# Moving the causal masks of the last attention pass's second half from GpSimd to VectorE, with a min-table in the freed pad tile and earlier row sends

A Trainium2 kernel in raw Bass, reviewed for correctness before it was run.

## The reference

~~~python
import numpy as np
import jax
import jax.numpy as jnp
def _softmax(x, axis=-1):
    return jax.nn.softmax(x, axis=axis)
def _gelu(x):
    return jax.nn.gelu(x, approximate=True)
def _silu(x):
    return jax.nn.silu(x)
def _sigmoid(x):
    return jax.nn.sigmoid(x)
def _layernorm(x, axis=-1, eps=1e-05):
    m = jnp.mean(x, axis=axis, keepdims=True)
    v = jnp.var(x, axis=axis, keepdims=True)
    return (x - m) / jnp.sqrt(v + eps)
def _scatter_add(tgt, idx, src, axis=0):
    return tgt.at[idx].add(src)
def _segment_sum(src, seg, n):
    return jax.ops.segment_sum(src, seg, n)
kernel_name = 'mk_adaln_d1_jaxref_r8_694864'
def setup_inputs(seed: int=0):
    np.random.seed(seed)
    _w = jnp.asarray
    def _L0_attn_setup():
        import jax, jax.numpy as jnp
        import numpy as np
        HIDDEN = 256
        NUM_HEADS = 16
        HEAD_DIM = HIDDEN // NUM_HEADS
        key = jax.random.key(seed)
        ks = jax.random.split(key, 5)
        B, S, H = (2, 256, HIDDEN)
        qkv_bound = float(np.sqrt(6.0 / (H + 3 * H)))
        out_bound = float(np.sqrt(6.0 / (H + H)))
        return {'x': jax.random.normal(ks[0], (B, S, H), dtype=jnp.float32), 'W_qkv': jax.random.uniform(ks[1], (3 * H, H), minval=-qkv_bound, maxval=qkv_bound, dtype=jnp.float32), 'b_qkv': jnp.zeros((3 * H,), dtype=jnp.float32), 'W_out': jax.random.uniform(ks[2], (H, H), minval=-out_bound, maxval=out_bound, dtype=jnp.float32), 'b_out': jnp.zeros((H,), dtype=jnp.float32)}
    _L0_attn_in = _L0_attn_setup()
    def _L0_ffn_setup():
        import jax, jax.numpy as jnp
        import numpy as np
        H = 256
        I = 176
        E = 16
        G = 4
        TOPK_GROUP = 2
        K = 4
        SI = 2 * I
        SCALE = 1.0
        NORM = True
        B, S = (4, 64)
        def _swiglu(h):
            g, u = jnp.split(h, 2, axis=-1)
            return jax.nn.silu(g) * u
        def _combine_weights(xt, gate_w):
            T = xt.shape[0]
            scores = jax.nn.softmax(xt @ gate_w.T, axis=-1)
            group_scores = scores.reshape(T, G, E // G).max(axis=-1)
            _, gidx = jax.lax.top_k(group_scores, TOPK_GROUP)
            gmask = jnp.zeros((T, G), bool).at[jnp.arange(T)[:, None], gidx].set(True)
            emask = jnp.repeat(gmask, E // G, axis=1)
            masked = jnp.where(emask, scores, 0.0)
            w, eidx = jax.lax.top_k(masked, K)
            if NORM:
                w = w / (w.sum(-1, keepdims=True) + 1e-20)
            w = w * SCALE
            return jnp.zeros((T, E), xt.dtype).at[jnp.arange(T)[:, None], eidx].add(w)
        key = jax.random.key(seed)
        ks = jax.random.split(key, 6)
        sc = lambda fan_in: 1.0 / np.sqrt(fan_in)
        return {'x': jax.random.normal(ks[0], (B, S, H), jnp.float32), 'gate_w': jax.random.normal(ks[1], (E, H), jnp.float32) * sc(H), 'expert_up_w': jax.random.normal(ks[2], (E, 2 * I, H), jnp.float32) * sc(H), 'expert_down_w': jax.random.normal(ks[3], (E, H, I), jnp.float32) * sc(I), 'shared_up_w': jax.random.normal(ks[4], (2 * SI, H), jnp.float32) * sc(H), 'shared_down_w': jax.random.normal(ks[5], (H, SI), jnp.float32) * sc(SI)}
    _L0_ffn_in = _L0_ffn_setup()
    _L0_c = _w((lambda *s: np.random.randn(*s).astype(np.float32) * 0.05)(2, 256))
    _L0_wmod = _w((lambda *s: np.random.randn(*s).astype(np.float32) * 0.05)(256, 6 * 256) * 256 ** (-0.5))
    _d = {'L0_attn_x': _L0_attn_in['x'], 'L0_attn_W_qkv': _L0_attn_in['W_qkv'], 'L0_attn_b_qkv': _L0_attn_in['b_qkv'], 'L0_attn_W_out': _L0_attn_in['W_out'], 'L0_attn_b_out': _L0_attn_in['b_out'], 'L0_ffn_gate_w': _L0_ffn_in['gate_w'], 'L0_ffn_expert_up_w': _L0_ffn_in['expert_up_w'], 'L0_ffn_expert_down_w': _L0_ffn_in['expert_down_w'], 'L0_ffn_shared_up_w': _L0_ffn_in['shared_up_w'], 'L0_ffn_shared_down_w': _L0_ffn_in['shared_down_w'], 'L0_c': _L0_c, 'L0_wmod': _L0_wmod}
    _x0 = _d['L0_attn_x']
    _d['L0_attn_x'] = jax.random.normal(jax.random.fold_in(jax.random.key(seed), 1), (2, 1024, 256), dtype=_x0.dtype)
    del _x0
    return _d
def reference(L0_attn_x, L0_attn_W_qkv, L0_attn_b_qkv, L0_attn_W_out, L0_attn_b_out, L0_ffn_gate_w, L0_ffn_expert_up_w, L0_ffn_expert_down_w, L0_ffn_shared_up_w, L0_ffn_shared_down_w, L0_c, L0_wmod):
    def _L0_attn_ref(x, W_qkv, b_qkv, W_out, b_out):
        import jax, jax.numpy as jnp
        import numpy as np
        HIDDEN = 256
        NUM_HEADS = 16
        HEAD_DIM = HIDDEN // NUM_HEADS
        B, S, H = x.shape
        qkv = x @ W_qkv.T + b_qkv
        q, k, v = jnp.split(qkv, 3, axis=-1)
        def to_heads(t):
            return t.reshape(B, S, NUM_HEADS, HEAD_DIM).transpose(0, 2, 1, 3)
        q, k, v = (to_heads(q), to_heads(k), to_heads(v))
        scale = HEAD_DIM ** (-0.5)
        scores = jnp.einsum('bnqd,bnkd->bnqk', q, k) * scale
        causal = jnp.triu(jnp.ones((S, S), dtype=bool), k=1)
        scores = jnp.where(causal, -jnp.inf, scores)
        attn = jax.nn.softmax(scores, axis=-1)
        out = jnp.einsum('bnqk,bnkd->bnqd', attn, v)
        out = out.transpose(0, 2, 1, 3).reshape(B, S, H)
        return out @ W_out.T + b_out
    def _L0_ffn_ref(x, gate_w, expert_up_w, expert_down_w, shared_up_w, shared_down_w):
        import jax, jax.numpy as jnp
        import numpy as np
        H = 256
        I = 176
        E = 16
        G = 4
        TOPK_GROUP = 2
        K = 4
        SI = 2 * I
        SCALE = 1.0
        NORM = True
        B, S = (4, 64)
        def _swiglu(h):
            g, u = jnp.split(h, 2, axis=-1)
            return jax.nn.silu(g) * u
        def _combine_weights(xt, gate_w):
            T = xt.shape[0]
            scores = jax.nn.softmax(xt @ gate_w.T, axis=-1)
            group_scores = scores.reshape(T, G, E // G).max(axis=-1)
            _, gidx = jax.lax.top_k(group_scores, TOPK_GROUP)
            gmask = jnp.zeros((T, G), bool).at[jnp.arange(T)[:, None], gidx].set(True)
            emask = jnp.repeat(gmask, E // G, axis=1)
            masked = jnp.where(emask, scores, 0.0)
            w, eidx = jax.lax.top_k(masked, K)
            if NORM:
                w = w / (w.sum(-1, keepdims=True) + 1e-20)
            w = w * SCALE
            return jnp.zeros((T, E), xt.dtype).at[jnp.arange(T)[:, None], eidx].add(w)
        Bq, Sq, _ = x.shape
        xt = x.reshape(-1, H)
        cw = _combine_weights(xt, gate_w)
        out = jnp.zeros_like(xt)
        for e in range(E):
            a = _swiglu(xt @ expert_up_w[e].T)
            out = out + cw[:, e:e + 1] * (a @ expert_down_w[e].T)
        out = out + _swiglu(xt @ shared_up_w.T) @ shared_down_w.T
        return out.reshape(Bq, Sq, H)
    x = L0_attn_x
    mod = (_silu(L0_c) @ L0_wmod).reshape(L0_c.shape[0], 6, 1, -1)
    sa, ca, ga, sb, cb, gb = (mod[:, 0], mod[:, 1], mod[:, 2], mod[:, 3], mod[:, 4], mod[:, 5])
    ga = (2 * (ga >= 0) - 1) * jnp.maximum(jnp.abs(ga), 0.25)
    gb = (2 * (gb >= 0) - 1) * jnp.maximum(jnp.abs(gb), 0.25)
    h = _layernorm(x, axis=-1) * (1 + ca) + sa
    x = x + ga * _L0_attn_ref(h, L0_attn_W_qkv, L0_attn_b_qkv, L0_attn_W_out, L0_attn_b_out)
    h = _layernorm(x, axis=-1) * (1 + cb) + sb
    x = x + gb * _L0_ffn_ref(h, L0_ffn_gate_w, L0_ffn_expert_up_w, L0_ffn_expert_down_w, L0_ffn_shared_up_w, L0_ffn_shared_down_w)
    return x
_drawn_inputs = setup_inputs
def setup_inputs(seed=0):
    import zlib
    import numpy as np
    out = dict(_drawn_inputs(seed))
    spreads = {'L0_attn_b_qkv': (0.0, 0.309), 'L0_attn_b_out': (0.0, 0.303)}
    factors = {'L0_attn_W_qkv': 2.676}
    for name, (base, spread) in spreads.items():
        noise = np.random.default_rng([zlib.crc32(name.encode()), seed]).standard_normal(out[name].shape)
        drawn = base * np.exp(spread * noise) if base else spread * noise
        out[name] = jnp.asarray(drawn.astype(out[name].dtype))
    for name, factor in factors.items():
        out[name] = (out[name] * factor).astype(out[name].dtype)
    return out
~~~

## The kernel before

This version passed the check below.

Parts that the change does not touch are left out, as marked.

~~~python
from contextlib import ExitStack
import concourse.bass as bass
from concourse import mybir
F32 = mybir.dt.float32
F32R = mybir.dt.float32r
BF16 = mybir.dt.bfloat16
F16 = mybir.dt.float16
I32 = mybir.dt.int32
U32 = mybir.dt.uint32
ALU = mybir.AluOpType
ACT = mybir.ActivationFunctionType
AX = mybir.AxisListType
P = 128
B, S, H = 2, 1024, 256
NH, HD = 16, 16
T = B * S
KH = H // P
NT = T // P
CH = 512
NC = T // CH
TPC = CH // P
HG = 4
NG = NH // HG
NIT = B * NG
KT = S // P
EPS = 1e-5
SCALE = float(HD) ** -0.5
NEG = -1.0e30
TWO_ONES = 1.0 + 0x3F80 / 2.0 ** 23
NE, EI = 16, 176
NGR, TOPG, TOPK = 4, 2, 4
EPG = NE // NGR
SI = 2 * EI
TAIL = EI - P
UPW = KH * 2 * EI
HIW = UPW + H
EW = 2 * HIW + H
RAW = HIW + H
NSH = 2
FEATS = [min(P, SI - f * P) for f in range(-(-SI // P))]
FC = len(FEATS)
SUP = 2 * SI
SHW = KH * SUP + FC * H
assert SHW == EW
SHALF = SHW // NSH
NW = NSH + NE
NB = T * TOPK // P + NE - 1
IDX_LOAD = 4
META = 3 * TOPK
ROWW = H + META
STR = T + P
SPARE = NB - T * TOPK // P
XROWS = NE * STR + SPARE * P
SUMS = 4
ZROWS = SUMS * (T + P)
SLOTS_PADDED = NE + SPARE + 1
assert SLOTS_PADDED % SUMS == 0
SLOT_ROWS = 17
assert SLOT_ROWS * P == STR
MAGIC = float(3 * 2 ** 22)
SLOTS = 3
LAST_SLOT = (NIT - 1) % SLOTS
N_PARTS = 3
NROW = 4
PART_RUNS = ((0, 3, 0, 0), (3, 2, 0, 1), (5, 1, 0, 2))
NPR = sum(n for _, n, _, _ in PART_RUNS) * HD
NAUG = NPR + 3
STAGE_DMAS = S // CH * 2 * len(PART_RUNS)
PART_DMAS = 2
def part_at(m, a):
    return a if m < KH else N_PARTS - 1 - a
assert sorted((q + i, N_PARTS - 1 - k - i) for _, n, q, k in PART_RUNS for i in range(n)) == [
    (a, b) for a in range(N_PARTS) for b in range(N_PARTS - a)]
ROWS = [(i, True, 0, (i + 1) * P) for i in range(TPC)]
for _i in range(TPC, KT):
    ROWS += [(_i, False, 0, CH), (_i, True, CH, (_i + 1) * P - CH)]
STEPS = [(qc, kt) for qc in range(S // CH) for kt in range(TPC * (qc + 1))]
NS = len(STEPS)
UNITS = len(ROWS) * HG
HEADS = NS * HG
EXP = 2
RING = 3
assert UNITS % RING == 0 and HEADS % RING == 0
assert len(ROWS) == NS
def on_diagonal(s):
    qc, kt = STEPS[s]
    return kt >= TPC * qc
EXTRA = 120
PRODUCTS_AFTER = HG - 1
def masked_before(s):
    return sum(HG // 2 for t in range(s) if on_diagonal(t))
NMASK = masked_before(NS)
def interleave():
    unit_cost = [w + 200 for _, _, _, w in ROWS for _ in range(HG)]
    head_cost = [CH - max(0, kt - TPC * qc) * P + EXTRA for qc, kt in STEPS for _ in range(HG)]
    order, u, units, heads = [], 0, 0, 0
    for p in range(HEADS):
        s = p // HG
        order.append(("scores", p))
        heads += head_cost[p]
        while u < UNITS and units * sum(head_cost) < heads * sum(unit_cost):
            order.append(("unit", u))
            units += unit_cost[u]
            u += 1
            if u == HG * TPC:
                order.append(("parts", 0))
        if p % HG == PRODUCTS_AFTER:
            order.append(("products", s - 1))
# ... lines 109 to 117 left out
    assert u == UNITS and order.index(("parts", 0)) < order.index(("max", 0))
    return order
ORDER = interleave()
M_ORDER = (0, 2, 1, 3)
QK_RING = 3
HIGH_AT, ROUND_AT = (1, 2, 4, 6), (3, 5, 7, 8)
ROW_BLOCKS = tuple(KH * r + k for r in (3, 4, 5, 2) for k in range(KH))
IDLE_FIRST = 12
DIAG_UNITS = TPC * HG
PER_V2, PER_QK3, PER_V3 = 4, 3, 2
assert DIAG_UNITS == TPC * PER_V2 and UNITS == DIAG_UNITS + 4 * KH * PER_QK3 + TPC * PER_V3
LN_STEPS = 2 * TPC + 2
LN2_STEPS = 2 * TPC
LATE_PE = {
# ... lines 132 to 137 left out
POST_PE = {
# ... lines 139 to 142 left out
IDLE_PE = {13: 10, 19: 4}
LATE_ACT = {
# ... lines 145 to 150 left out
POST_ACT = {
# ... lines 152 to 154 left out
PRE = NSH + 9
NPRE = NW - PRE
EARLY_RAW = {1: (11, 12), 2: (13,), 3: (14,), 4: (15, 16), 5: (17,)}
EARLY_STORES = {1: (11,), 2: (12,), 3: (13, 14), 4: (15, 16), 5: (17,)}
PRE_POOL = {(1, 7): [11], (2, 7): [12], (3, 5): [13], (3, 6): [14], (4, 4): [15], (4, 5): [16], (5, 7): [17]}
RAW_IN, HIGH_MADE, TAIL_MADE, LOW_MADE = 16, 17, 18, 19
WORDS_OUT, WORDS_IN = LOW_MADE + 48, LOW_MADE + 48 + 16
LATE_POOL = {
    (0, 4): [("setup",)], (3, 4): [("const",)], (0, 5): [("pads",)],
    **{(1 + i // 4, 4 + i % 4): [("bias", i)] for i in range(8)},
    (5, 0): [("root", 0)], (6, 0): [("root", 1)], (7, 9): [("root", 2)],
    (5, 4): [("rows", 0, 0)], (5, 5): [("rows", 0, 1)], (5, 6): [("rows", 0, 2)], (5, 7): [("rows", 0, 3)],
    (6, 4): [("rows", 1, 0)], (6, 5): [("rows", 1, 1)], (6, 6): [("rows", 1, 2)], (6, 7): [("rows", 1, 3)],
    (6, 11): [("send", 0, 0, 1)], (7, 0): [("send", 0, 1, 2)], (7, 1): [("send", 0, 2, 3)], (7, 2): [("send", 0, 3, 4)],
    (7, 3): [("send", 0, 4, 5)], (7, 4): [("send", 0, 5, 8)], (7, 5): [("send", 0, 8, 11)], (7, 6): [("send", 0, 11, 14)],
    (7, 7): [("send", 0, 14, 16)], (7, 8): [("send", 1, 0, 1)],
}
POST_POOL = {
    -1: [("send", 1, 1, 16)], 1: [("send", 2, 0, 2), ("root", 3), ("send", 2, 2, 16)], 9: [("send", 3, 0, 16)],
}
SEL_DONE, PLACED, POS_DONE, ROUTE_STEPS = 24, 31, 33, 33
UNIT_DVE = {
    (4, 22): [("res", 0, 0)], (4, 34): [("res", 0, 1)], **{(4, 36 + t): [("stats", 0, t)] for t in range(TPC)},
    **{(4, 41 + t): [("aggr", 0, t)] for t in range(TPC)}, (5, 24): [("res", 1, 0)],
    (5, 34): [("res", 1, 1)], **{(5, 36 + t): [("stats", 1, t)] for t in range(TPC)},
    **{(5, 41 + t): [("aggr", 1, t)] for t in range(TPC)}, (6, 1): [("soft", 0)],
    **{(6, 5 + i): [("route", 0, 1 + i, 2 + i)] for i in range(23)},
    **{(6, 28 + i): [("route", 0, SEL_DONE + i, SEL_DONE + 1 + i)] for i in range(7)},
    (6, 38): [("route", 0, PLACED, PLACED + 1)], (6, 40): [("route", 0, PLACED + 1, POS_DONE)],
    (6, 47): [("soft", 1)],
}
LATE_DVE = {
    (7, 0): [("route", 1, 1, 12)], (7, 1): [("route", 1, 12, 24)], (7, 2): [("lo", 0), ("lo", 1)], (7, 3): [("lo", 2)],
    (7, 4): [("route", 1, SEL_DONE, POS_DONE)], (7, 6): [("ta", 2, 0), ("ta", 2, 1)], (7, 7): [("res", 2, 0)],
# ... lines 189 to 191 left out
POST_DVE = {
# ... lines 193 to 199 left out
LATE_SUMS = {7: (5, 6), 12: (10, 11)}
EARLY_LOADS = {6: (3, 4, 5), 7: (6,)}
POST_SP = {
# ... lines 203 to 205 left out
LAST_OUT = 5
WORK_BANK = {"ta": None, "h": None, "pj": None, "lg": 0, "px": 1, "cnt": 0, "tab": 1}
def bank_uses():
# ... lines 209 to 212 left out
    def work(piece, early):
        if piece[0] not in WORK_BANK:
            return
        fixed = 2 if piece in (("lg", 2), ("px", 2)) else WORK_BANK[piece[0]]
        book(piece, "t" if early else piece[2] if fixed is None else fixed)
    book(("max", 0, 0), "t")
    for n in range(NIT):
        for what, i in ORDER:
            if what == "max" and (i == 1 or n < NIT - 1):
# ... lines 222 to 234 left out
USE = bank_uses()
S_ORDER = [("u", 0, 0), ("u", 0, 1), ("u", 0, 2), ("u", 1, 0), ("u", 1, 1), ("d", 0, 0), ("d", 0, 1), ("u", 1, 2), ("u", 2, 0),
# ... lines 237 to 240 left out
SN = len(S_ORDER)
AHR = 5
GRING, GLATE, YRING = 12, 4, 4
IWRING = 16
PLACE = [0, 1, 2, 3, 4, 5, 6, 13, 16, 17, 7, 14, 15, 8, 9, 10, 11, 12]
assert sorted(PLACE) == list(range(NW))
PLACE_STEPS = ((5, 6.0), (6, 2.0), (8, -11.0), (9, 6.0), (11, -8.0))
assert all(PLACE[NSH + e] == NSH + e + sum(d for first, d in PLACE_STEPS if e >= first) for e in range(NE))
BLOCK_DVE = {1: [("lo", 10)]}
BLOCK_SP = {3: [("final", 11), ("final", 12), ("final", 13)], 7: [("final", 14), ("final", 15), ("final", 16), ("final", 17)]}
for _table, _lead in ((BLOCK_DVE, 5), (BLOCK_SP, NSH + 1)):
    assert all(_s <= _p[1] - _lead for _s in _table for _p in _table[_s])
MIN_NEEDED = T * TOPK // P
assert MIN_NEEDED % YRING == 0
COUNT_AT = 8
PE_PAIRS, DVE_PAIRS = (1, 2, 4, 6, 7), (0, 3, 5)
LAST_PAIR = NT // 2 - 1
assert LAST_PAIR in PE_PAIRS and sorted(PE_PAIRS + DVE_PAIRS) == list(range(NT // 2))
END_ORDER = (0, 3, 1, 2, 5, 4, 6, 7)
assert END_ORDER[-1] == LAST_PAIR and all(
    tuple(k for k in END_ORDER if k in pairs) == pairs for pairs in (PE_PAIRS, DVE_PAIRS))
ADD_STEPS = 4
Z_PARTS = 2
SP_LOAD, SP_AHEAD = 4, 6
TOT_STEPS, COUNT_STEPS, N_FCONST, PADS_MADE = 13, 4, 11, 5
def program(nc, x, wqk, bqk, wv, bv, wout, bout, cT, wmod, wgate, wsh, wexp, qkd, modrows, hTd, xd, padd, zd, wd, out):
    with ExitStack() as ctx:
        def sem(name):
            return ctx.enter_context(nc.semaphore(name))
# ... lines 270 to 280 left out
        KEEP, ROWSZ, ATT, OUTSZ, EARLY = 18560, 7168, 110592, 28672, 47872
        BASE = 16512
        keep = Area(BASE, KEEP)
        X = keep.put("X", [P, NT, H], F32)
# ... lines 285 to 293 left out
        MP = keep.put("MP", [P, 3, HG, TPC], BF16)
        MT = [keep.put(f"MT{i}", [3 * HG * TPC, P], BF16) for i in range(2)]
        R = keep.put("R", [P, TPC, HG], F32)
# ... lines 297 to 304 left out
        TQ = rows.put("TQ", [P, NT], F32)
        EBR = rows.put("EBR", [P, NB], F32)
        dg = rows.put("dg", [P, 2, NB + 1], F16)
        YIX = rows.put("YIX", [P, NB], U32)
        IW = rows.put("IW", [P, IWRING, 2], F32)
        RK = rows.put("RK", [P, TPC, TOPK], F32)
# ... lines 311 to 325 left out
        AP = outs.put("AP", [P, 2, 3, 4, CH], BF16)
        PT = [AP[:, i] for i in range(2)]
        A = AP[:, :, :, :, :].rearrange("p i a m c -> p (i a m c)").bitcast(F32)[:, 0:NIT * CH].rearrange(
# ... lines 329 to 331 left out
        OT = [outs.put(f"OT{i}", [P, CH], F32) for i in range(2)]
# ... lines 333 to 349 left out
        MCOL = NROW * KH * B
        MC = raw[:, KH * 3 * H:KH * 3 * H + MCOL]
        MCg = [raw[:, KH * 3 * H + (1 + i) * MCOL:KH * 3 * H + (1 + i) * MCOL + MCOL // 2].rearrange(
            "p (m b) -> p m b", b=B) for i in range(3)]
        MCT = raw[0:MCOL, KH * 3 * H + 4 * MCOL:KH * 3 * H + 4 * MCOL + P]
        xn = [Pr[i][:, :, :].rearrange("p a (t h) -> p (a t) h", h=H) for i in range(2)]
        Fq = [Pr[2 + m // 2][:, m % 2, :] for m in range(4)]
        W = nc.alloc_sbuf_tensor_at("W", [P, NW, EW], F32R, offset=att0)
# ... lines 358 to 361 left out
        SX, XH = [None, None], [None, None]
# ... lines 363 to 372 left out
        AT = under.put("AT", [P, KH, CH], F32)
# ... lines 374 to 377 left out
        PADZ = under.put("PADZ", [P, H], F32)
        Z = nc.alloc_sbuf_tensor_at("Z", [P, SUMS, NT, H], F32, offset=att0 + NSH * EW * 4)
        assert NSH * EW + SUMS * NT * H <= PLACE[NW - 1] * EW
        late = Area(att0 + NW * EW * 4, early0 + EARLY - att0 - NW * EW * 4)
        PRE_AT = late.at
        SA, SH = [], []
# ... lines 384 to 386 left out
        GROW = -(-ROWW * 4 // 32) * 32
        assert (GRING - GLATE) * GROW <= EW * 4
        G = [late.put(f"G{i}", [P, ROWW], F32) if i < GLATE else
# ... lines 390 to 399 left out
        Y = [Yall[:, i, :] for i in range(YRING)]
        hot = late.put("hot", [P, TPC, TOPK, NE], F16)
        PROD = late.put("PROD", [P, NE * NE], F32)
# ... lines 403 to 424 left out
        SEL = late.put("SEL", [P, NT, NE], F16)
# ... lines 426 to 430 left out
        PADM = nc.alloc_sbuf_tensor_at("PADM", [P, SLOTS_PADDED, META], F32, offset=Y0_AT)
        assert SLOTS_PADDED * META <= YRING * H
        allb = [ctx.enter_context(nc.psum_tensor(f"bank{i}", [P, CH], F32))[:, :] for i in range(8)]
# ... lines 434 to 532 left out
        G_FROM = [0] * GLATE + [16 * n for n in turns] + [16 * STAGE_DMAS * n for n in turns] + [48 * turns[0], 48 * turns[1]]
# ... lines 534 to 551 left out
        W_DMAS = 3
        ONES_MADE = 6
        N_CONST = ONES_MADE + 16 * SLOTS
# ... lines 555 to 566 left out
        TAB_STEPS = 2 + 2 * len(PLACE_STEPS)
        assert SUMS * Z_PARTS <= PRE
        Z_IN = 16 + RAW_IN
# ... lines 570 to 592 left out
        def pad_experts(queue, which, lo, hi):
            queue.wait_ge(prow_ready, 1)
            queue.wait_ge(pad_kept, 16 * 4)
            _, first = nc.values_load_multi_w_load_instructions(
                prow[0:1, lo:hi], engines=(which,), min_val=0, max_val=NE * STR - P,
# ... lines 598 to 620 left out
        EARLY_ROWS = 2
# ... lines 622 to 635 left out
        def _(sp):
# ... lines 637 to 650 left out
            sp.dma_start(Wo[:, :, :], wout).then_inc(w_in, 16)
            sp.dma_start(Bo[:, :], bout.rearrange("(a n) -> a n", a=1).broadcast_to([P, H])).then_inc(w_in, 16)
            def write_parts(c):
                for i in range(4):
# ... lines 655 to 679 left out
            def load_turned(c):
                if c < 2:
                    sp.wait_ge(e_ps, (NIT - 1) * HEADS)
                    sp.wait_ge(pv_done, (NIT - 1) * NS)
                else:
                    sp.wait_ge(s_ps, FC * (c - 1))
                sp.wait_ge(hT_out[c], 32)
                sp.dma_start(SX[c % 2][:, :, :], hTd[c].rearrange("p (k n) -> p k n", k=KH)).then_inc(sx_in[c % 2], 16)
            def keep_pads():
                sp.wait_ge(pad_made, PADS_MADE)
                zeros = PADZ[:, :].unsqueeze(1)
                sp.dma_start(padd.rearrange("e p w -> p e w")[:, :, 0:H],
                             zeros.broadcast_to([P, NE, H])).then_inc(pad_kept, 16)
                sp.dma_start(padd.rearrange("e p w -> p e w")[:, :, H:ROWW], PADM[:, 0:NE, :]).then_inc(pad_kept, 16)
                spare = xd[NE * STR:XROWS, :].rearrange("(e p) w -> p e w", p=P)
                sp.dma_start(spare[:, :, 0:H], zeros.broadcast_to([P, SPARE, H])).then_inc(pad_kept, 16)
                sp.dma_start(spare[:, :, H:ROWW], PADM[:, NE:NE + SPARE, :]).then_inc(pad_kept, 16)
            def place_free(k):
                if PLACE[k] in (7, 8):
# ... lines 699 to 705 left out
                if PLACE[k] in (14, 15):
                    sp.wait_ge(aT_ps, KH * NC)
                    for c in (1, 3):
                        sp.wait_ge(xs_out[c], 16 * TPC * TOPK)
                    sp.wait_ge(oT_ps, 2 * NIT)
                if PLACE[k] in (16, 17):
                    sp.wait_ge(logit_ps, NC)
                    sp.wait_ge(hT_out[NC - 1], 32)
            def load_words(k):
                if k == 0:
                    sp.wait_ge(staged_v[LAST_SLOT], 16 * (1 + (NIT - 1) // SLOTS))
                if k in (3, 6):
                    sp.wait_ge(e_ps, (5 + k // 3) * HEADS)
                    sp.wait_ge(pv_done, (5 + k // 3) * NS)
                place_free(k)
                raw, words = (Wshraw[k], wsh[:, k * SHALF:(k + 1) * SHALF]) if k < NSH else (Wraw[PLACE[k]], wexp[k - NSH])
                sp.dma_start(raw[:, :], words).then_inc(w_raw[k], 16)
            def load_raw(k):
                if k in (PRE, PRE + 1):
                    sp.wait_ge(pad_kept, 16 * 4)
                else:
                    sp.wait_ge(w_raw[k - 2], WORDS_OUT)
# ... lines 728 to 738 left out
            def body(n, at, first, last):
                if n == -1:
                    sp.wait_ge(const_done, ONES_MADE)
                    for i in range(SLOTS):
                        first = 0 if i else 1
                        sp.dma_start(Ks[i][NPR:NAUG, first:HG, :],
                                     Ks[0][NPR:NAUG, 0:1, :].broadcast_to([NAUG - NPR, HG - first, S])).then_inc(const_done, 16)
                    write_tile(0, 0)
                    write_tile(0, 1)
# ... lines 748 to 767 left out
                    sp.dma_start(gate[:, :, :], modrows[:, 3 * H:4 * H].rearrange(
                        "(a b) h -> a b h", a=1).broadcast_to([P, B, H])).then_inc(modrow_out, 16)
                    sp.wait_ge(bank_read["t"], USE[("max", 0, 0)][1] + 1)
                    aug(sp, 0, 0)
# ... lines 772 to 776 left out
                    for i, dst in enumerate((SBr, CBr, GBr)):
                        sp.dma_start(dst[:, :, :], modrows[:, i * H:(i + 1) * H].rearrange(
                            "(a b) h -> a b h", a=1).broadcast_to([P, B, H])).then_inc(modrow_in, 16)
                    return
                slot = at(0)[0]
# ... lines 782 to 787 left out
                if n + SLOTS - 1 < NIT:
                    sp.wait_ge(e_ps, n * HEADS + 1)
                    sp.wait_ge(pv_done, n * NS + 1)
                    stage(n + (SLOTS - 1), (slot + SLOTS - 1) % SLOTS)
# ... lines 792 to 809 left out
            def load_block(b):
# ... lines 811 to 827 left out
                if b == GLATE:
                    sp.wait_ge(s_down, 2 * NC)
                sp.wait_ge(w_lo, NSH + min(b, PRE - NSH - 1) + 1)
                if PRE <= b + NSH < NW:
                    sp.wait_ge(w_raw[b + NSH], WORDS_IN)
# ... lines 833 to 853 left out
            for r in range(SUMS):
                least = MIN_NEEDED if r == SUMS - 1 else NE - SUMS + 1 + r
                sends = [sp.value_load(zwait[:, r * YRING + i:r * YRING + i + 1], min_val=16 * -(-(least - i) // YRING),
                                       max_val=16 * -(-(NB - i) // YRING)) for i in range(YRING)]
                for i in range(YRING):
# ... lines 859 to 874 left out
        def _(pool):
            nc.gpsimd.memset(ident[:, :], 0.0).then_inc(ident_done, 1)
            pool.wait_ge(ident_done, 1)
            nc.gpsimd.affine_select(out=ident[:, :], in_=ident[:, :], compare_op=ALU.not_equal, fill=1.0,
                                    base=0, pattern=[[-1, P]], channel_multiplier=1).then_inc(ident_done, 1)
            nc.gpsimd.memset(mask[:, :], 0.0).then_inc(const_done, 1)
            nc.gpsimd.memset(Vall[:, :, :, :, HD:HD + 1], 1.0).then_inc(const_done, 1)
# ... lines 882 to 885 left out
            nc.gpsimd.affine_select(out=mask[:, :], in_=mask[:, :], compare_op=ALU.is_ge, fill=NEG,
                                    base=0, pattern=[[-1, P]], channel_multiplier=1).then_inc(const_done, 1)
            pool.wait_ge(const_done, 5)
            pool.wait_ge(xn_ready, TPC)
# ... lines 890 to 894 left out
            nc.gpsimd.tensor_tensor(Wvl[:, :, :], Wv, Wvh[:, :, :].bitcast(F32), ALU.subtract).then_inc(wsplit_lo, 1)
            nc.gpsimd.tensor_copy(Bvb[:, :, :], Bvc[:, :].unsqueeze(2).broadcast_to([P, KH, P])).then_inc(wsplit_lo, 1)
            pool.wait_ge(parts_done[0], 4 * (S // CH))
            tiles = 4 * (NC - S // CH)
# ... lines 899 to 922 left out
            def add_bias(i):
# ... lines 924 to 928 left out
                t, b = X[:, 2 * i:2 * i + 2, :], i // (NT // 2 // B)
                nc.gpsimd.tensor_tensor(t, t, gbias[:, b, :].unsqueeze(1).broadcast_to([P, 2, H]),
                                        ALU.add).then_inc(xg_ready, 1)
            def constants():
                nc.gpsimd.iota(iota16[:, :], pattern=[[1, NE]], base=0, channel_multiplier=0,
                               allow_small_or_imprecise_dtypes=True).then_inc(fconst, 1)
                nc.gpsimd.iota(estr[:, :], pattern=[[STR, NE]], base=0, channel_multiplier=0,
                               allow_small_or_imprecise_dtypes=True).then_inc(fconst, 1)
                nc.gpsimd.iota(TQ[:, :], pattern=[[1, NT]], base=0, channel_multiplier=NT,
                               allow_small_or_imprecise_dtypes=True).then_inc(fconst, 1)
                nc.gpsimd.iota(part[:, :], pattern=[[0, 1]], base=0, channel_multiplier=1,
                               allow_small_or_imprecise_dtypes=True).then_inc(fconst, 1)
                nc.gpsimd.memset(ones[:, :], 1.0).then_inc(fconst, 1)
# ... lines 942 to 948 left out
                pool.wait_ge(fconst, 8)
                nc.gpsimd.affine_select(out=tri[:, :], in_=tri[:, :], compare_op=ALU.is_ge, fill=0.0,
                                        base=-1, pattern=[[1, P]], channel_multiplier=-1).then_inc(fconst, 1)
                nc.gpsimd.affine_select(out=lowg[:, :, :], in_=lowg[:, :, :], compare_op=ALU.is_ge, fill=1.0,
                                        base=0, pattern=[[-1, NGR], [1, NGR]], channel_multiplier=0).then_inc(fconst, 1)
                nc.gpsimd.affine_select(out=lowincl[:, :, :], in_=lowincl[:, :, :], compare_op=ALU.is_ge, fill=0.0,
                                        base=0, pattern=[[1, NE], [-1, NE]], channel_multiplier=0).then_inc(fconst, 1)
            def make_pads():
                nc.gpsimd.memset(PADZ[:, :], 0.0).then_inc(pad_made, 1)
                nc.gpsimd.memset(PADM[:, :, :], -1.0).then_inc(pad_made, 1)
                pool.wait_ge(pad_made, 2)
                nc.gpsimd.iota(PADM[:, 0:NE, 0:1], pattern=[[1, NE], [0, 1]], base=0, channel_multiplier=0,
                               allow_small_or_imprecise_dtypes=True).then_inc(pad_made, 1)
                nc.gpsimd.memset(PADM[:, NE:SLOTS_PADDED, 0:1], NE - 1.0).then_inc(pad_made, 1)
                nc.gpsimd.iota(PADM[:, :, TOPK:TOPK + 1].rearrange("p (a b) m -> p a b m", b=SUMS),
                               pattern=[[0, SLOTS_PADDED // SUMS], [P, SUMS], [0, 1]], base=SUMS * T,
                               channel_multiplier=1, allow_small_or_imprecise_dtypes=True).then_inc(pad_made, 1)
            def root(c):
                pool.wait_ge(ln2_step, LN2_STEPS * (c + 1))
                if c == 0:
                    nc.gpsimd.memset(rvar2[:, TPC:2 * TPC], -0.5)
                nc.gpsimd.tensor_scalar(rvar2[:, 0:TPC], mv2[:, :, 1], EPS, None, ALU.add).then_inc(rstd2_done, 1)
                pool.wait_ge(rstd2_done, 2 * c + 1)
                nc.gpsimd.tensor_tensor(rstd2[:, :], rvar2[:, 0:TPC], rvar2[:, TPC:2 * TPC], ALU.pow).then_inc(rstd2_done, 1)
            def make_rows(c, t):
                n, b = c * TPC + t, c // (S // CH)
                rows_waits(pool, c, t)
                nc.gpsimd.tensor_scalar(chosen(c)[:, t, 0:H], X[:, n, :], mv2[:, t, 0:1], rstd2[:, t:t + 1],
                                        ALU.subtract, ALU.mult).then_inc(h_step, 1)
                pool.wait_ge(h_step, 2 * n + 1)
                nc.gpsimd.tensor_tensor(chosen(c)[:, t, 0:H], chosen(c)[:, t, 0:H], CBr[:, b, :], ALU.mult).then_inc(h_step, 1)
                pool.wait_ge(h_step, 2 * n + 2)
                nc.gpsimd.tensor_tensor(chosen(c)[:, t, 0:H], chosen(c)[:, t, 0:H], SBr[:, b, :], ALU.add).then_inc(h_rows, 1)
# ... lines 982 to 1005 left out
            def work(piece):
                what = piece[0]
                if what == "setup":
                    setup()
                if what == "bias":
                    add_bias(piece[1])
                if what == "const":
                    constants()
                if what == "root":
                    root(piece[1])
                if what == "rows":
                    make_rows(piece[1], piece[2])
                if what == "send":
                    send_rows(piece[1], piece[2], piece[3])
                if what == "pads":
                    make_pads()
            def body(n, at, first, last):
                if n == -1:
                    return
                for s in range(NS):
                    if on_diagonal(s):
                        for pair in range(HG // 2):
                            k = masked_before(s) + pair
                            pool.wait_ge(exp_done, n * (EXP * HEADS) + EXP * (HG * s + 2 * pair + 2))
                            nc.gpsimd.tensor_tensor(tick[:, k:k + 1], ident[:, 0:1], ident[:, 0:1], ALU.mult)
                            v = Pr[(2 * s + pair) % 4][:, :, 0:P]
                            nc.gpsimd.affine_select(out=v, in_=v, compare_op=ALU.is_ge, fill=0.0, base=0,
                                                    pattern=[[0, 2], [1, P]], channel_multiplier=-1).then_inc(masked, 1)
                    for piece in LATE_POOL.get((n, s), ()):
                        work(piece)
                    for k in PRE_POOL.get((n, s), ()):
                        split_item(k)
            attention(body)
            for s in range(-1, SN):
                for piece in POST_POOL.get(s, ()):
                    work(piece)
# ... lines 1042 to 1054 left out
        def _(act):
# ... lines 1056 to 1168 left out
            def rows_high(c):
                act.wait_ge(sx_in[c % 2], 16 * (c // 2 + 1))
                if c == 1:
                    act.wait_ge(pv_done, NIT * NS)
                if c >= 2:
                    act.wait_ge(s_ps, FC * (c - 1))
# ... lines 1175 to 1189 left out
            def body(n, at, first, last):
# ... lines 1191 to 1196 left out
                for s in range(NS):
                    qc, kt = STEPS[s]
                    w = CH - (max(0, kt - TPC * qc)) * P
                    for j in range(HG):
                        p = HG * s + j
                        act.wait_ge(e_ps, n * HEADS + (p + 1))
                        if j == 0 and not (n == 0 and s < 2):
                            act.wait_ge(pv_done, n * NS + (s - 1))
                        nc.scalar.activation(Pr[(2 * s + j // 2) % 4][:, j % 2, 0:w], ebank[p % RING][:, 0:w],
                                             ACT.Exp, scale=SCALE).then_inc(exp_done, EXP)
                        if j == 1:
                            for piece in LATE_ACT.get((n, s), ()):
# ... lines 1209 to 1215 left out
            def s_gates(c, f):
# ... lines 1217 to 1220 left out
                else:
                    act.wait_ge(pv_done, NIT * NS)
                nc.scalar.activation(s_gate[i % 2][0:n, :], s_up[i % 2][0][0:n, :], ACT.Silu).then_inc(s_silu, 1)
            def s_round(c, f):
# ... lines 1225 to 1269 left out
        def _(dve):
# ... lines 1271 to 1328 left out
            def row_columns():
# ... lines 1330 to 1334 left out
                nc.vector.tensor_scalar(dst[:, one:two], ps[:, one:two], 1.0, None, ALU.add).then_inc(modrow_step, 1)
                nc.vector.tensor_scalar(MCg[0], ps[:, two:four], 0.0, 2.0, ALU.is_ge, ALU.mult).then_inc(modrow_step, 1)
                nc.vector.tensor_scalar(MCg[1], ps[:, two:four], -1.0, 0.25, ALU.mult, ALU.max).then_inc(modrow_step, 1)
                dve.wait_ge(modrow_step, 4)
# ... lines 1339 to 1400 left out
            def max_copy(n, half, prior):
                dve.wait_ge(mpT_ps, n * 2 + (half + 1))
                if prior is not None:
                    dve.wait_ge(aug_in[prior[0]][half], prior[1] * 48 + 48)
                nc.vector.tensor_copy(MT[half][:, :], tb.bitcast(BF16)[0:3 * HG * TPC, 0:P]).then_inc(bank_read["t"], 1)
            def normalise(o):
                n, qc = o // 2, o % 2
                ps = tb.rearrange("p (t j d) -> p t j d", t=TPC, j=HG)
                dve.wait_ge(oT_ps, o + 1)
                if o == 0:
                    for c in range(2):
                        dve.wait_ge(parts_out[c], 16 * 4 * PART_DMAS * B)
                nc.vector.reciprocal(R[:, :, :], ps[:, :, :, HD]).then_inc(rec_done, 1)
                dve.wait_ge(rec_done, o + 1)
                dst = A[:, qc, :, n:n + 1, :].rearrange("p t a (j d) -> p (t a) j d", j=HG)
                nc.vector.tensor_tensor(dst, ps[:, :, :, 0:HD], R[:, :, :].unsqueeze(3).broadcast_to([P, TPC, HG, HD]),
                                        ALU.mult).then_inc(bank_read["t"], 1)
            def residual(c, i):
                if c == 0 and i == 0:
                    dve.wait_ge(xg_ready, NT // 2)
                t = X[:, c * TPC + 2 * i:c * TPC + 2 * i + 2, :]
                dve.wait_ge(y1_ps, 2 * c + i + 1)
                nc.vector.tensor_tensor(t, t, bank_of(("pj", c, i)).rearrange("p (t h) -> p t h", h=H),
                                        ALU.add).then_inc(read_of(("pj", c, i)), 1)
            def statistics(c, t):
                if t == 0:
                    was_read(dve, ("pj", c, 0))
                    was_read(dve, ("pj", c, 1))
                    if c:
                        dve.wait_ge(h_rows, TPC * c)
                nc.vector.bn_stats(stats2[:, t, :], X[:, c * TPC + t, :]).then_inc(ln2_step, 1)
            def averages(c, t):
                if t == 0:
# ... lines 1434 to 1446 left out
            def soften(c):
# ... lines 1448 to 1454 left out
                dve.wait_ge(route_step, c * ROUTE_STEPS + 1)
                nc.vector.tensor_tensor(rt["logit"][:, :, :], logits, rt["max"][:, :].unsqueeze(2).broadcast_to([P, TPC, NE]),
                                        ALU.subtract).then_inc(read_of(("lg", c)), 1)
            def route(c, lo, hi):
                did = [1]
                cols = slice(c * TPC, (c + 1) * TPC)
                EF = chosen(c)[:, :, H:H + TOPK]
# ... lines 1462 to 1520 left out
            def totals():
# ... lines 1522 to 1533 left out
                pv = PROD[:, :].rearrange("p (e k) -> p e k", e=NE)
                tt(pv, nblk[:, :].unsqueeze(1).broadcast_to([P, NE, NE]), lowincl[:, :, :], ALU.mult).then_inc(tot_step, 1)
                ts(gap[:, :], nblk[:, :], -1.0, float(SLOT_ROWS), ALU.mult, ALU.add).then_inc(tot_step, 1)
                after(4)
# ... lines 1538 to 1544 left out
                red(rsum[:, :], cgap[:, :], AX.X, ALU.add).then_inc(tot_step, 1)
                ts(eclip[:, :], ecol[:, :], NE - 1.0, None, ALU.min).then_inc(tot_step, 1)
                after(10)
                tt(rcol[:, :], rsum[:, :], part[:, :], ALU.add).then_inc(tot_step, 1)
# ... lines 1549 to 1563 left out
            def block_tables():
# ... lines 1565 to 1570 left out
                for i, (first, d) in enumerate(PLACE_STEPS):
                    if i > 1:
                        dve.wait_ge(tab_ready, 2 * i + 1)
                    nc.vector.tensor_scalar(by if i else moved, experts, float(first), d, ALU.is_ge, ALU.mult).then_inc(tab_ready, 1)
                    if i:
                        dve.wait_ge(tab_ready, 2 * i + 2)
                        nc.vector.tensor_tensor(moved, moved, by, ALU.add).then_inc(tab_ready, 1)
                dve.wait_ge(tab_ready, TAB_STEPS - 1)
                nc.vector.scalar_tensor_tensor(out=ebt[0:1, :], in0=experts, scalar=NE - 1.0, in1=moved,
                                               op0=ALU.min, op1=ALU.add).then_inc(tab_ready, 1)
            def rows_low(c):
                dve.wait_ge(sx_high, c + 1)
# ... lines 1583 to 1611 left out
            def body(n, at, first, last):
                if n == -1:
# ... lines 1614 to 1621 left out
                            row_maximum(0, u)
                    max_parts(0, 0)
                    last_v = UNITS - TPC * PER_V3
                    for u in range(DIAG_UNITS, last_v):
                        row_maximum(0, u)
                        if u == DIAG_UNITS + 2 * KH * PER_QK3 - 1:
                            max_copy(0, 0, None)
                    for v in range(2):
                        for u in range(last_v + 2 * PER_V3 * v, last_v + 2 * PER_V3 * (v + 1)):
                            row_maximum(0, u)
                    return
                max_parts(n, 1)
                if last:
                    max_copy(n, 1, at(-1))
                    for s in range(NS):
                        if s == 3:
                            normalise(n * 2 - 1)
                        if s == LAST_OUT:
                            normalise(n * 2)
                        for piece in LATE_DVE.get((n, s), ()):
                            work(piece)
                    return
                for what, i in ORDER:
                    if what == "unit":
                        row_maximum(n + 1, i)
                        for piece in UNIT_DVE.get((n, i), ()):
                            work(piece)
                    if what == "parts":
                        max_parts(n + 1, 0)
                    if what == "max" and i == 1:
                        max_copy(n, 1, None if n == 0 else at(-1))
# ... lines 1653 to 1671 left out
            def s_add(c, i):
# ... lines 1673 to 1676 left out
                if n >= 2:
                    dve.wait_ge(x_add, n - 1)
                nc.vector.tensor_tensor(y, s_out[i].rearrange("p (t h) -> p t h", t=2), GBr[:, c // (S // CH), :].unsqueeze(1)
                                        .broadcast_to([P, 2, H]), ALU.mult).then_inc(s_gated, 1)
                dve.wait_ge(s_gated, n + 1)
                t = X[:, 2 * n:2 * n + 2, :]
# ... lines 1683 to 1762 left out
        def _(pe):
# ... lines 1764 to 1880 left out
            def products(n, slot, s):
# ... lines 1882 to 1884 left out
                if on_diagonal(s):
                    pe.wait_ge(masked, n * NMASK + masked_before(s + 1))
                else:
                    pe.wait_ge(exp_done, n * (EXP * HEADS) + EXP * HG * (s + 1))
                if kt == 0 and (n or qc):
                    pe.wait_ge(ot_ready, n * 2 + qc)
# ... lines 1891 to 1895 left out
            def scores(n, slot, turn, p):
# ... lines 1897 to 1901 left out
                if n or p >= RING:
                    pe.wait_ge(exp_done, n * (EXP * HEADS) + EXP * (p - RING + 1))
                nc.tensor.matmul(ebank[p % RING][:, 0:CH - q0], Ks[slot][0:NAUG, j, kt * P:(kt + 1) * P],
                                 Qs[slot][0:NAUG, qc, j, q0:CH], start=True, stop=True).then_inc(e_ps, 1)
# ... lines 1906 to 1934 left out
            def logits(c):
# ... lines 1936 to 1938 left out
                if c == 2:
                    pe.wait_ge(ot_ready, 2 * NIT)
                if c == 0:
                    pe.wait_ge(wg_in, 16)
# ... lines 1943 to 1991 left out
            def body(n, at, first, last):
# ... lines 1993 to 1999 left out
                if last:
                    pe.wait_ge(m_red, NIT * UNITS)
                for what, i in ORDER:
                    if what == "scores":
# ... lines 2004 to 2027 left out
            products(NIT - 1, (NIT - 1) % SLOTS, NS - 1)
            pe.wait_ge(exp_done, NIT * EXP * HEADS)
            def s_multiply(c, f):
                i, n = FC * c + f, FEATS[f]
# ... lines 2032 to 2169 left out
def kernel(**inputs):
# ... lines 2171 to 2207 left out
    for name, a in arrays.items():
        a = np.ascontiguousarray(a)
        maps["in_" + name] = a
        args.append(nc.dram_tensor("in_" + name, a.shape, mybir.dt.from_np(a.dtype), kind="ExternalInput").ap())
    args.append(nc.dram_tensor("qk_parts", (2, B, NG, N_PARTS, HD * HG, S), BF16, kind="Internal").ap())
    args.append(nc.dram_tensor("mod_rows", (B, NROW * H), F32, kind="Internal").ap())
    args.append(nc.dram_tensor("turned_rows", (NC, P, KH * CH), F32, kind="Internal").ap())
    args.append(nc.dram_tensor("chosen_rows", (XROWS, ROWW), F32, kind="Internal").ap())
    args.append(nc.dram_tensor("pad_rows", (NE, P, ROWW), F32, kind="Internal").ap())
    args.append(nc.dram_tensor("expert_rows", (ZROWS, H), F32, kind="Internal").ap())
    args.append(nc.dram_tensor("expert_words", (NPRE, P, EW), F32, kind="Internal").ap())
    args.append(nc.dram_tensor("out", (T, H), F32, kind="ExternalOutput").ap())
# ... lines 2220 to 2223 left out
~~~

## The change

In the last attention iteration GpSimd both masks the diagonal score tiles and sends routed rows. The change moves the masks of the second query chunk to VectorE, which takes an elementwise minimum with a table holding 3.0e38 where a key is allowed and 0 where it is not. The table is built once by GpSimd in `PADZ`, after the pad rows have been copied out of it. GpSimd uses the time saved to send three more slices of chunk 1's rows inside the attention loop instead of after it.

~~~diff
--- before.py
+++ after.py
@@ -57,8 +57,9 @@
 assert SLOTS_PADDED % SUMS == 0
 SLOT_ROWS = 17
 assert SLOT_ROWS * P == STR
 MAGIC = float(3 * 2 ** 22)
+LARGE = 3.0e38
 SLOTS = 3
 LAST_SLOT = (NIT - 1) % SLOTS
 N_PARTS = 3
 NROW = 4
@@ -89,8 +90,10 @@
 PRODUCTS_AFTER = HG - 1
 def masked_before(s):
     return sum(HG // 2 for t in range(s) if on_diagonal(t))
 NMASK = masked_before(NS)
+def masked_by_vector(n, s):
+    return n == NIT - 1 and STEPS[s][0] == S // CH - 1
 def interleave():
     unit_cost = [w + 200 for _, _, _, w in ROWS for _ in range(HG)]
     head_cost = [CH - max(0, kt - TPC * qc) * P + EXTRA for qc, kt in STEPS for _ in range(HG)]
     order, u, units, heads = [], 0, 0, 0
@@ -166,12 +169,12 @@
     (5, 4): [("rows", 0, 0)], (5, 5): [("rows", 0, 1)], (5, 6): [("rows", 0, 2)], (5, 7): [("rows", 0, 3)],
     (6, 4): [("rows", 1, 0)], (6, 5): [("rows", 1, 1)], (6, 6): [("rows", 1, 2)], (6, 7): [("rows", 1, 3)],
     (6, 11): [("send", 0, 0, 1)], (7, 0): [("send", 0, 1, 2)], (7, 1): [("send", 0, 2, 3)], (7, 2): [("send", 0, 3, 4)],
     (7, 3): [("send", 0, 4, 5)], (7, 4): [("send", 0, 5, 8)], (7, 5): [("send", 0, 8, 11)], (7, 6): [("send", 0, 11, 14)],
-    (7, 7): [("send", 0, 14, 16)], (7, 8): [("send", 1, 0, 1)],
+    (7, 7): [("send", 0, 14, 16)], (7, 8): [("send", 1, 0, 4)], (2, 4): [("least",)],
 }
 POST_POOL = {
-    -1: [("send", 1, 1, 16)], 1: [("send", 2, 0, 2), ("root", 3), ("send", 2, 2, 16)], 9: [("send", 3, 0, 16)],
+    -1: [("send", 1, 4, 16)], 1: [("send", 2, 0, 2), ("root", 3), ("send", 2, 2, 16)], 9: [("send", 3, 0, 16)],
 }
 SEL_DONE, PLACED, POS_DONE, ROUTE_STEPS = 24, 31, 33, 33
 UNIT_DVE = {
     (4, 22): [("res", 0, 0)], (4, 34): [("res", 0, 1)], **{(4, 36 + t): [("stats", 0, t)] for t in range(TPC)},
@@ -962,8 +965,14 @@
                 nc.gpsimd.memset(PADM[:, NE:SLOTS_PADDED, 0:1], NE - 1.0).then_inc(pad_made, 1)
                 nc.gpsimd.iota(PADM[:, :, TOPK:TOPK + 1].rearrange("p (a b) m -> p a b m", b=SUMS),
                                pattern=[[0, SLOTS_PADDED // SUMS], [P, SUMS], [0, 1]], base=SUMS * T,
                                channel_multiplier=1, allow_small_or_imprecise_dtypes=True).then_inc(pad_made, 1)
+            def least_kept():
+                pool.wait_ge(pad_kept, 16 * 4)
+                nc.gpsimd.memset(PADZ[:, 0:P], LARGE).then_inc(pad_made, 1)
+                pool.wait_ge(pad_made, PADS_MADE + 1)
+                nc.gpsimd.affine_select(out=PADZ[:, 0:P], in_=PADZ[:, 0:P], compare_op=ALU.is_ge, fill=0.0,
+                                        base=0, pattern=[[1, P]], channel_multiplier=-1).then_inc(pad_made, 1)
             def root(c):
                 pool.wait_ge(ln2_step, LN2_STEPS * (c + 1))
                 if c == 0:
                     nc.gpsimd.memset(rvar2[:, TPC:2 * TPC], -0.5)
@@ -1018,13 +1027,15 @@
                 if what == "send":
                     send_rows(piece[1], piece[2], piece[3])
                 if what == "pads":
                     make_pads()
+                if what == "least":
+                    least_kept()
             def body(n, at, first, last):
                 if n == -1:
                     return
                 for s in range(NS):
-                    if on_diagonal(s):
+                    if on_diagonal(s) and not masked_by_vector(n, s):
                         for pair in range(HG // 2):
                             k = masked_before(s) + pair
                             pool.wait_ge(exp_done, n * (EXP * HEADS) + EXP * (HG * s + 2 * pair + 2))
                             nc.gpsimd.tensor_tensor(tick[:, k:k + 1], ident[:, 0:1], ident[:, 0:1], ALU.mult)
@@ -1414,8 +1425,13 @@
                 dve.wait_ge(rec_done, o + 1)
                 dst = A[:, qc, :, n:n + 1, :].rearrange("p t a (j d) -> p (t a) j d", j=HG)
                 nc.vector.tensor_tensor(dst, ps[:, :, :, 0:HD], R[:, :, :].unsqueeze(3).broadcast_to([P, TPC, HG, HD]),
                                         ALU.mult).then_inc(bank_read["t"], 1)
+            def mask_pair(n, s, pair):
+                dve.wait_ge(exp_done, n * (EXP * HEADS) + EXP * (HG * s + 2 * pair + 2))
+                dve.wait_ge(pad_made, PADS_MADE + 2)
+                v = Pr[(2 * s + pair) % 4][:, :, 0:P]
+                nc.vector.tensor_tensor(v, v, PADZ[:, 0:P].unsqueeze(1).broadcast_to([P, 2, P]), ALU.min).then_inc(masked, 1)
             def residual(c, i):
                 if c == 0 and i == 0:
                     dve.wait_ge(xg_ready, NT // 2)
                 t = X[:, c * TPC + 2 * i:c * TPC + 2 * i + 2, :]
@@ -1633,8 +1649,11 @@
                 max_parts(n, 1)
                 if last:
                     max_copy(n, 1, at(-1))
                     for s in range(NS):
+                        if on_diagonal(s) and masked_by_vector(n, s):
+                            for pair in range(HG // 2):
+                                mask_pair(n, s, pair)
                         if s == 3:
                             normalise(n * 2 - 1)
                         if s == LAST_OUT:
                             normalise(n * 2)
~~~

## The check

The check is the build for the chip, then a run in the instruction-level simulator with its race detector on. The run must end, and the outputs must be finite and agree with the reference within bounds. The ways it can end:

A. it passes
B. a data race: two accesses to the same memory (SBUF, PSUM or DRAM) that nothing orders, a PSUM bank conflict among them
C. a semaphore race: a wait that different increments can meet, or an increment or clear that is not ordered with a wait and can change what the wait sees
D. deadlock or hang: instructions wait on each other for ever, whether the build finds the cycle, the simulator stops, or the run times out
E. NaN or inf turns up in an output or on the way
F. wrong values: finite, but they differ from the reference by more than the check allows
G. a read of memory that was never written or still holds another tile's data, or an access out of bounds
H. the build refuses the kernel: no space, an operand or instruction that the hardware rules do not allow, or a check of the builder such as low-precision accumulation
I. the chip stops the program with an error

## The review, before the run

**The min-table in `PADZ`.** `make_pads` raises `pad_made` to 5 (`PADS_MADE`). `keep_pads` waits for 5, then its four DMAs bring `pad_kept` to 64.
- `least_kept` waits `pool.wait_ge(pad_kept, 16 * 4)`, so the memset cannot overtake the DMA reads of `zeros`.
- The memset makes `pad_made` 6, its wait is `PADS_MADE + 1`, and `affine_select` makes it 7. `mask_pair` waits for `PADS_MADE + 2` = 7. The counts agree.
- `load_raw(11)` on SP at n = 1 already waits on `pad_kept`, so the new wait at n = 2 should not block.
- `PADZ` sits in `under`. By the sizes it should be covered by W place 17, which `place_free` holds until `logit_ps` reaches `NC`. The last logits depend on the last products, which wait for `masked`, so the overwrite is ordered after the VectorE reads.

**Mask numerics.** The predicate `[[1, P]]` with `channel_multiplier=-1` keeps column >= partition, the same as the old select. Exponentials are non-negative, so min with 3.0e38 keeps them and min with 0 clears them. The broadcast `[P, 2, P]` matches `v`.

**`masked` with two producers.** For n = 7, GpSimd masks s = 0..3 and VectorE masks s = 8..11. Each step still gives two increments, so `n * NMASK + masked_before(s + 1)` holds. The VectorE increments come after the GpSimd ones. `exp_done` for s = 8 needs ACT to have passed `pv_done` for s = 6, and those products follow the GpSimd masks.

**Row sends.** (1,0,4) and then (1,4,16) cover 0..16 once, in order. The VectorE routing they need is placed at (7,4), ahead of the send at (7,8). The body of `send_rows` is not shown.

**VectorE order in the last pass.** `mask_pair` stands ahead of each step's late pieces. Whether a piece before s = 8 needs PE work queued behind `products` of s = 8 depends on `LATE_PE`, which is not shown. This is a smaller deadlock risk.

**The schedule dictionary deserves the least trust.** `LATE_POOL` already contains `**{(1 + i // 4, 4 + i % 4): [("bias", i)] for i in range(8)}`. Its keys are (1,4), (1,5), (1,6), (1,7), (2,4), (2,5), (2,6), (2,7). For i = 4 the key is (1 + 1, 4 + 0) = (2,4).

The change adds `(2, 4): [("least",)]` later in the same literal. Python keeps the last value for a repeated key, without an error. The list at (2,4) is therefore only `[("least",)]`, and `("bias", 4)` disappears.

`add_bias(4)` never runs. Each `add_bias` adds one to `xg_ready`, so the semaphore stops at 7. `residual(0, 0)` executes `dve.wait_ge(xg_ready, NT // 2)`, and `NT // 2` = 16 // 2 = 8. The old count was exactly 8, and no other increment of `xg_ready` is visible.

VectorE reaches that wait at `UNIT_DVE[(4, 22)]`. It stops there, inside the row maxima for iteration 5. Those maxima never finish, so PE, ACT, GpSimd and SP run out of work behind them.

Without the wait, X tiles 8 and 9 would lack the gated output bias and give wrong values. The wait comes first, so the run does not reach a comparison. No visible assertion checks that all eight bias pieces are scheduled, so the build is unlikely to refuse it.

The fix is to put both pieces in one list, or to give `least` an unused key.

Chances: A 2%, B 3%, C 1%, D 90%, E 0.5%, F 2%, G 0.5%, H 1%, I 0%.

Forecast: D

## The result

The version deadlocked.

~~~text
DeadlockException: Deadlock detected!
simulate(): machine quiescent with 19 timeline(s) still parked — deadlock:
  core 0 I-10140: parked on DeviceAcquire { device: Engine { engine: PE, component: WAIT_STAGE }, role: OTHER, parts: DeviceParts { mask: 65535, mode: 0 } }
  core 0 I-10140: parked on SemWait { wait: SyncWait { sync_type: semaphore, id: 145, ant_name: Some("m_red"), wait_mode: sem_ge_imm, wait_value: Some(264), wait_reg: None }, receive_overhead_ns: 29 }
  core 0 I-10142: parked on DeviceAcquire { device: Engine { engine: PE, component: WAIT_STAGE }, role: OTHER, parts: DeviceParts { mask: 65535, mode: 0 } }
  core 0 I-2149: parked on SemWait { wait: SyncWait { sync_type: semaphore, id: 155, ant_name: Some("exp_done"), wait_mode: sem_ge_imm, wait_value: Some(452), wait_reg: None }, receive_overhead_ns: 35 }
  core 0 I-2150: parked on DeviceAcquire { device: Engine { engine: Pool, component: WAIT_STAGE }, role: OTHER, parts: DeviceParts { mask: 65535, mode: 0 } }
  core 0 I-2152: parked on DeviceAcquire { device: Engine { engine: Pool, component: WAIT_STAGE }, role: OTHER, parts: DeviceParts { mask: 65535, mode: 0 } }
  core 0 I-2153: parked on DeviceAcquire { device: Engine { engine: Pool, component: WAIT_STAGE }, role: OTHER, parts: DeviceParts { mask: 65535, mode: 0 } }
  core 0 I-2155: parked on DeviceAcquire { device: Engine { engine: Pool, component: WAIT_STAGE }, role: OTHER, parts: DeviceParts { mask: 65535, mode: 0 } }
  core 0 I-2156: parked on DeviceAcquire { device: Engine { engine: Pool, component: WAIT_STAGE }, role: OTHER, parts: DeviceParts { mask: 65535, mode: 0 } }
  core 0 I-2158: parked on DeviceAcquire { device: Engine { engine: Pool, component: WAIT_STAGE }, role: OTHER, parts: DeviceParts { mask: 65535, mode: 0 } }
  core 0 I-2159: parked on DeviceAcquire { device: Engine { engine: Pool, component: WAIT_STAGE }, role: OTHER, parts: DeviceParts { mask: 65535, mode: 0 } }
  core 0 I-2161: parked on DeviceAcquire { device: Engine { engine: Pool, component: WAIT_STAGE }, role: OTHER, parts: DeviceParts { mask: 65535, mode: 0 } }
  core 0 I-2167: parked on DeviceAcquire { device: Engine { engine: Pool, component: ISSUE_QUEUE }, role: OTHER, parts: DeviceParts { mask: 65535, mode: 0 } }
  core 0 I-3877: parked on SemWait { wait: SyncWait { sync_type: semaphore, id: 154, ant_name: Some("e_ps"), wait_mode: sem_ge_imm, wait_value: Some(217), wait_reg: None }, receive_overhead_ns: 4 }
  core 0 I-498: parked on SemWait { wait: SyncWait { sync_type: semaphore,
~~~

## The repair

A later version passed the same check. Against the failing version:

~~~diff
--- before.py
+++ after.py
@@ -164,19 +164,19 @@
 WORDS_OUT, WORDS_IN = LOW_MADE + 48, LOW_MADE + 48 + 16
 LATE_POOL = {
     (0, 4): [("setup",)], (3, 4): [("const",)], (0, 5): [("pads",)],
     **{(1 + i // 4, 4 + i % 4): [("bias", i)] for i in range(8)},
     (5, 0): [("root", 0)], (6, 0): [("root", 1)], (7, 9): [("root", 2)],
     (5, 4): [("rows", 0, 0)], (5, 5): [("rows", 0, 1)], (5, 6): [("rows", 0, 2)], (5, 7): [("rows", 0, 3)],
     (6, 4): [("rows", 1, 0)], (6, 5): [("rows", 1, 1)], (6, 6): [("rows", 1, 2)], (6, 7): [("rows", 1, 3)],
     (6, 11): [("send", 0, 0, 1)], (7, 0): [("send", 0, 1, 2)], (7, 1): [("send", 0, 2, 3)], (7, 2): [("send", 0, 3, 4)],
     (7, 3): [("send", 0, 4, 5)], (7, 4): [("send", 0, 5, 8)], (7, 5): [("send", 0, 8, 11)], (7, 6): [("send", 0, 11, 14)],
-    (7, 7): [("send", 0, 14, 16)], (7, 8): [("send", 1, 0, 4)], (2, 4): [("least",)],
+    (7, 7): [("send", 0, 14, 16)], (7, 8): [("send", 1, 0, 4)], (4, 4): [("least",)],
 }
 POST_POOL = {
     -1: [("send", 1, 4, 16)], 1: [("send", 2, 0, 2), ("root", 3), ("send", 2, 2, 16)], 9: [("send", 3, 0, 16)],
 }
 SEL_DONE, PLACED, POS_DONE, ROUTE_STEPS = 24, 31, 33, 33
 UNIT_DVE = {
     (4, 22): [("res", 0, 0)], (4, 34): [("res", 0, 1)], **{(4, 36 + t): [("stats", 0, t)] for t in range(TPC)},
     **{(4, 41 + t): [("aggr", 0, t)] for t in range(TPC)}, (5, 24): [("res", 1, 0)],
     (5, 34): [("res", 1, 1)], **{(5, 36 + t): [("stats", 1, t)] for t in range(TPC)},
~~~

## Why

The fault is a repeated key in one dictionary literal. `LATE_POOL` holds `**{(1 + i // 4, 4 + i % 4): [("bias", i)] for i in range(8)}`, whose keys run from (1,4) to (1,7) and from (2,4) to (2,7). For i = 4 the key is (2,4). The change appends `(2, 4): [("least",)]` further along the same literal. Python keeps the last value for a repeated key and says nothing, so `("bias", 4)` is gone.

`work(piece)` therefore never calls `add_bias(4)`. Each `add_bias` ends in one increment of `xg_ready`, so the semaphore stops at 7. `residual(0, 0)` does `dve.wait_ge(xg_ready, NT // 2)`, which is 16 // 2 = 8.

In code order, the GpSimd bias pieces stand at n = 1 and n = 2. The VectorE waiter stands at `(4, 22): [("res", 0, 0)]`, inside pass n = 4. GpSimd has passed all its bias pieces by then, so VectorE waits for an increment that no visible instruction gives.

The tool's numbers agree with that stop:
- At n = 4 VectorE runs `row_maximum(n + 1, i)` and then the piece. `UNITS` is 12 × 4 = 48. PE's wait in the last pass, `pe.wait_ge(m_red, NIT * UNITS)`, implies one `m_red` increment per unit. Units 0 to 22 of iteration 5 bring it to 5 × 48 + 23 = 263.
- PE is parked on `m_red` with `wait_value: Some(264)`, one more than that count.
- The wait on `e_ps` for 217 is 4 × 48 + 25. It fits ACT's `act.wait_ge(e_ps, n * HEADS + (p + 1))` at n = 4, p = 24, a score that PE has not made.
- The wait on `exp_done` for 452 is 4 × 96 + 2 × 34. It fits GpSimd's first mask pair at n = 4, s = 8, and the parked Pool instructions listed beside it agree.

So GpSimd waits for ACT, ACT for PE, PE for VectorE, and VectorE for the dropped increment.

The repair changes one key: `(4, 4): [("least",)]` in place of `(2, 4): [("least",)]`. No other entry of `LATE_POOL` has the key (4,4). `PRE_POOL` has one, but it is a separate table read by its own loop. All eight bias pieces are emitted again and `xg_ready` can reach 8.

This is a cure: the wait is untouched and the missing work, including the bias on X tiles 8 and 9, is restored. `least` at n = 4 still precedes its readers, because `mask_pair` runs only at n = 7 and waits for `PADS_MADE + 2`. The VectorE masks, the min-table and the new split of the sends are the same in the failing and the passing version, so they are not the cause.

The printed tool text breaks off before any line naming `xg_ready`, so the VectorE wait is inferred from the 263 against 264 and from the repair. The lines of `row_maximum` and PE's ring wait on `m_red` are left out above.

## On a chip

A chip would hang too: the wait for 8 is a real instruction and the printed code gives seven matching increments, so VectorE would never go on and the run would time out. This rests on the code and on the Trainium skill's "Debugging Trainium Hangs", which names unsatisfiable semaphore waits as a cause of kernel hangs; no chip run is shown.

## The review in hindsight

The review named the cause and the right letter. The deciding step was writing out the keys of the comprehension and finding that "For i = 4 the key is (1 + 1, 4 + 0) = (2,4)", then carrying the lost piece to the count of 7 against the wait for `NT // 2` = 8.

It also placed the stop correctly at `UNIT_DVE[(4, 22)]`, inside the row maxima for iteration 5. The tool's `m_red` wait of 264 is exactly one more than those maxima could have given by then.

It settled deadlock against wrong values by order: the missing bias would spoil X tiles 8 and 9, but the wait comes before any comparison. Its checks of the min-table and of the two producers of `masked` are consistent with the repaired version, which keeps both and passes. No real flaw shows.

## What to carry to other kernels

When a change adds an entry to a schedule kept as a dictionary literal, expand every comprehension in that literal and compare the keys, since a repeated key drops the earlier piece in silence. Then recount the increments each scheduled piece gives against the waits that depend on them. In a deadlock report, turn each wait value back into pass and step: a wait value one above the count that its producer reaches at some step suggests that the producer stopped at that step.
